# A change to a kernel

A Trainium2 kernel in Tile for eight cores. Each change is traced through the code before it is run; then its result is given, and at the end why.

## The inputs

From the reference program:

~~~python
kernel_name = 'mk_macaron_d1_jaxref_r8_86c20f'
~~~

The reference program's inputs, by name, type and shape, before any split over the cores:

~~~text
L0_attn_x: bfloat16 [4, 512, 512]
L0_attn_Wqkv: bfloat16 [512, 384]
L0_attn_bqkv: bfloat16 [384]
L0_attn_Wo: bfloat16 [128, 512]
L0_attn_bo: bfloat16 [512]
L0_ffn_router_w: bfloat16 [512, 16]
L0_ffn_router_b: bfloat16 [16]
L0_ffn_router_bias: bfloat16 [16]
L0_ffn_ew1: bfloat16 [16, 512, 128]
L0_ffn_eb1: bfloat16 [16, 128]
L0_ffn_ew2: bfloat16 [16, 512, 128]
L0_ffn_eb2: bfloat16 [16, 128]
L0_ffn_ew3: bfloat16 [16, 128, 512]
L0_ffn_eb3: bfloat16 [16, 512]
L0_ffn_sw1: bfloat16 [512, 256]
L0_ffn_sb1: bfloat16 [256]
L0_ffn_sw2: bfloat16 [512, 256]
L0_ffn_sb2: bfloat16 [256]
L0_ffn_sw3: bfloat16 [256, 512]
L0_ffn_sb3: bfloat16 [512]
~~~

## The kernel

This version passes the check below.

~~~python
import concourse.bass as bass
from concourse import mybir
from concourse.libnrt import ArmIdentity, get_dma_mask_from_physical, logical_to_physical_core_id
import ml_dtypes
import numpy as np
BF = mybir.dt.bfloat16
F32 = mybir.dt.float32
U32 = mybir.dt.uint32
ALU = mybir.AluOpType
ACT = mybir.ActivationFunctionType
AX = mybir.AxisListType
ET = mybir.EngineType
CORE = (ET.PE, ET.Activation, ET.DVE)
E = 16
D = 512
NBASE = 4
LEVELS = ((4,), (5,), (6,), (7,), (8, 9), (10, 11), (12, 13, 14, 15))
def input_shard_spec():
    return {"L0_attn_x": (("core_a", "core_b"), "hbm", None)}
def kernel(tc, ins, outs):
    nc = tc.nc
    out = outs[0]
    g = {k[3:]: v for k, v in ins.items()}
    with (
        tc.sbuf_pool(name="const", bufs=1) as cp,
        tc.sbuf_pool(name="work", bufs=2) as wp,
        tc.sbuf_pool(name="big", bufs=1) as bp,
        tc.psum_pool(name="ps", bufs=2) as pp,
        tc.manual_schedule(engines={*CORE, ET.SP}),
    ):
        x0 = [bp.tile([128, D], BF, name=f"x0_{j}") for j in range(2)]
        xv = g["attn_x"][0, :, :].rearrange("(p j) d -> j p d", j=2)
        nc.scalar.preload_act_table_set("natural_log_exp_and_others")
        nc.sync.dma_start(out=x0[0][:], in_=xv[0])
        nc.scalar.dma_start(out=x0[1][:], in_=xv[1])
        rb = cp.tile([128, E], BF, name="rb")
        nc.sync.dma_start(out=rb[:], in_=g["ffn_router_b"][:].partition_broadcast(128))
        rbias = cp.tile([128, E], BF, name="rbias")
        nc.scalar.dma_start(out=rbias[:], in_=g["ffn_router_bias"][:].partition_broadcast(128))
        cst = np.zeros((128, 273), dtype=np.float32)
        cst[:, :128] = np.eye(128)
        cst[:16, 128:144] = np.tril(np.ones((16, 16)))
        cst[:, 144] = np.arange(128)
        cst[:, 145:273] = 2 * np.eye(128)
        ident = cp.tile([128, 273], BF, name="ident")
        nc.sync.dma_start(out=ident[:], in_=nc.inline_tensor(cst.astype(ml_dtypes.bfloat16), name="cst")[:, :])
        rw = cp.tile([128, 4, E], BF, name="rw")
        nc.sync.dma_start(out=rw[:], in_=g["ffn_router_w"][:, :].rearrange("(p k) e -> p k e", k=4))
        sw1 = cp.tile([128, 4, 256], BF, name="sw1")
        sw2 = cp.tile([128, 4, 256], BF, name="sw2")
        sw3 = cp.tile([128, 2, D], BF, name="sw3")
        sb = cp.tile([128, 2, 2], BF, name="sb")
        eb12 = cp.tile([16, 2, 128], BF, name="eb12")
        nc.sync.dma_start(out=eb12[:, 0, :], in_=g["ffn_eb1"][:, :])
        nc.sync.dma_start(out=eb12[:, 1, :], in_=g["ffn_eb2"][:, :])
        nc.sync.dma_start(out=sw1[:], in_=g["ffn_sw1"][:, :].rearrange("(p k) i -> p k i", k=4))
        nc.sync.dma_start(out=sw2[:], in_=g["ffn_sw2"][:, :].rearrange("(p k) i -> p k i", k=4))
        pid_act = nc.scalar.partition_id()
        epsx = cp.tile([128, 1], F32, name="epsx")
        nc.gpsimd.memset(epsx[:], 1e-5)
        epsy = cp.tile([128, 1], F32, name="epsy")
        nc.gpsimd.memset(epsy[:], 4e-5)
        b3 = cp.tile([128, D], BF, name="b3")
        b3e = cp.tile([128, D], BF, name="b3e")
        nc.gpsimd.memset(b3e[:], 0.0)
        rows = cp.tile([128, 384], BF, name="rows")
        wqkv = cp.tile([128, 4, 384], BF, name="wqkv")
        wo = cp.tile([128, D], BF, name="wo")
        bo = cp.tile([128, D], BF, name="bo")
        nc.gpsimd.dma_start(out=sb[:, 0, :], in_=g["ffn_sb1"][:].rearrange("(p k) -> p k", k=2))
        nc.gpsimd.dma_start(out=sb[:, 1, :], in_=g["ffn_sb2"][:].rearrange("(p k) -> p k", k=2))
        ones = cp.tile([128, 512], BF, name="ones")
        nc.vector.memset(ones[:], 1.0)
        gT = cp.tile([128, 256], BF, name="gT")
        inv = cp.tile([128, 128], BF, name="inv")
        nc.vector.memset(inv[:], 1.0 / 128)
        inv2 = cp.tile([128, 128], BF, name="inv2")
        nc.vector.memset(inv2[:], 1.0 / 64)
        gate = cp.tile([128, 2, 128], BF, name="gate")
        nc.vector.memset(gate[:], 0.0)
        nc.vector.memset(gate[:, :, E:E + 1], 1.0)
        mk = cp.tile([128, 2, 128], BF, name="mk")
        nc.vector.memset(mk[:], 0.0)
        w1 = [cp.tile([128, 4, 128], BF, name=f"w1_{s}") for s in range(E)]
        w2 = [cp.tile([128, 4, 128], BF, name=f"w2_{s}") for s in range(E)]
        w3 = [cp.tile([128, D], BF, name=f"w3_{s}") for s in range(E)]
        w3l = bp.tile([128, D], BF, name="w3l")
        hT = {k: bp.tile([128, 256], BF, name="h%s%d" % k) for k in [("s", 0), ("s", 1)] + [("e", i) for i in range(NBASE)]}
        for i in range(NBASE, E):
            hT["e", i] = hT["e", NBASE - 1]
        scale = 128 ** -0.5
        def warm(n):
            wt = pp.tile([128, 512], F32, name="wt", tag="hp", bufs=3)
            for _ in range(n):
                nc.tensor.matmul(wt[:], ones[:, 0:128], ones[:], start=True, stop=True)
        def stats(x, mv):
            st = wp.tile([128, 6], F32, name="st", tag="st")
            nc.vector.bn_stats(st[:], x[:])
            return lambda: nc.vector.bn_aggr(mv, st[:])
        def transpose(tp, xn, dg, ks=range(4)):
            xk = xn[:].rearrange("t (p k) -> t k p", k=4)
            for n, k in enumerate(ks):
                nc.tensor.matmul(tp[:, n, :], xk[:, k, :], dg, start=True, stop=True)
        def layernorm(xt, eps, n0, n1, hooks={}):
            def hook(n):
                if n in hooks:
                    hooks[n]()
            mv = wp.tile([128, 2, 2], F32, name="mv", tag="mv")
            xT = wp.tile([128, 4, 256], BF, name="xT", tag="xT")
            lv = wp.tile([128, 2], F32, name="lv", tag="lv")
            rstd = wp.tile([128, 2], F32, name="rstd", tag="rstd")
            xn = [wp.tile([128, D], BF, name=f"xn{j}", tag=f"xn{j}") for j in range(2)]
            dg = wp.tile([128, 2, 128], BF, name="dg", tag="dg")
            def scale_of(j):
                nc.scalar.activation(lv[:, j:j + 1], mv[:, j, 1:2], ACT.Ln, bias=eps[:])
                hook("Ln%d" % j)
                nc.scalar.activation(rstd[:, j:j + 1], lv[:, j:j + 1], ACT.Exp, scale=-0.5)
            aggr = stats(xt[0], mv[:, 0, :])
            hook("stats")
            aggr()
            hook("aggr0")
            aggr = stats(xt[1], mv[:, 1, :])
            scale_of(0)
            nc.scalar.activation(xn[0][:], xt[0][:], ACT.Identity, bias=mv[:, 0, 0:1], scale=-1.0)
            nc.vector.tensor_scalar(dg[:, 0, :], ident[:, 0:128], rstd[:, 0:1], -1.0, ALU.mult, ALU.mult)
            hook("dg0")
            aggr()
            hook("aggr1")
            scale_of(1)
            nc.vector.tensor_scalar(xn[1][:], xt[1][:], mv[:, 1, 0:1], None, ALU.subtract)
            hook("xn1")
            nc.vector.tensor_scalar(dg[:, 1, :], ident[:, 0:128], rstd[:, 1:2], None, ALU.mult)
            hook("dg1")
            tp = [pp.tile([128, k, 128], F32, name="tp", tag="misc", bufs=3) for k in (4, 2, 2)]
            warm(n0)
            transpose(tp[0], xn[0], dg[:, 0, :])
            nc.scalar.copy(xT[:, :, 0:128], tp[0][:])
            warm(n1)
            for n in range(2):
                transpose(tp[1 + n], xn[1], dg[:, 1, :], (2 * n, 2 * n + 1))
            hook("tp")
            nc.vector.tensor_copy(xT[:, 0:2, 128:256], tp[1][:])
            nc.scalar.copy(xT[:, 2:4, 128:256], tp[2][:])
            hook("end")
            return xT
        order = cp.tile([128, E], U32, name="order")
        sbf = cp.tile([128, 4], F32, name="sbf")
        def sort():
            sl = cp.tile([128, E], F32, name="sl")
            key = cp.tile([128, E], F32, name="key")
            left = cp.tile([128, E], F32, name="left")
            bm = cp.tile([128, 1], F32, name="bm")
            def fetch(s0):
                reg = nc.values_load_multi_w_load_instructions(order[0:1, s0:s0 + 8], engines=[ET.SP], min_val=0, max_val=E - 1,
                                                               skip_runtime_bounds_check_because="indices into a row of 16")[1]
                for i in range(8):
                    e, s = reg[i], s0 + i
                    nc.sync.dma_start(out=w1[s][:], in_=g["ffn_ew1"][bass.ds(e, 1), :, :].rearrange("e (p k) i -> p (e k) i", k=4))
                    nc.sync.dma_start(out=w2[s][:], in_=g["ffn_ew2"][bass.ds(e, 1), :, :].rearrange("e (p k) i -> p (e k) i", k=4))
                    nc.sync.dma_start(out=w3[s][:], in_=g["ffn_ew3"][bass.ds(e, 1), :, :].rearrange("e p d -> p (e d)"))
                    if s == 0:
                        nc.sync.dma_start(out=sw3[:], in_=g["ffn_sw3"][:, :].rearrange("(p k) i -> p k i", k=2))
                    if s == 5:
                        nc.sync.dma_start(out=wqkv[:], in_=g["attn_Wqkv"][:, :].rearrange("(p k) i -> p k i", k=4))
                        nc.sync.dma_start(out=rows[:], in_=g["attn_bqkv"][:].partition_broadcast(128))
                        nc.sync.dma_start(out=wo[:], in_=g["attn_Wo"][:, :])
                        nc.sync.dma_start(out=bo[:], in_=g["attn_bo"][:].partition_broadcast(128))
            def spread():
                nc.vector.tensor_scalar(key[:], rb[:], bm[:], -60.0, ALU.subtract, ALU.max)
            def first():
                nc.vector.max(sl[:, 0:8], key[:])
                nc.vector.max_index(order[:, 0:8], sl[:, 0:8], key[:])
                fetch(0)
                nc.vector.match_replace(left[:], sl[:, 0:8], key[:], -3.0e38)
                nc.vector.max(sl[:, 8:16], left[:])
            def second():
                nc.vector.max_index(order[:, 8:16], sl[:, 8:16], left[:])
                fetch(8)
                nc.vector.tensor_tensor(oh[0:16, 0:16], order[0:16, :], ident[0:16, 144:145].to_broadcast([16, 16]), ALU.is_equal)
            return {
                "stats": lambda: nc.vector.tensor_reduce(bm[:], rb[:], AX.X, ALU.max),
                "aggr0": spread,
                "Ln0": lambda: nc.scalar.activation(key[:], key[:], ACT.Exp, scale=-1.0),
                "dg0": lambda: nc.vector.tensor_scalar(key[:], key[:], 4.5399930e-05, 1.0, ALU.mult, ALU.add),
                "aggr1": lambda: nc.vector.reciprocal(key[:], key[:]),
                "xn1": lambda: nc.vector.tensor_tensor(key[:], key[:], rbias[:], ALU.add),
                "dg1": first,
                "end": second,
            }
        oh = cp.tile([128, 128], BF, name="oh")
        b12 = cp.tile([128, 2, 16], F32, name="b12")
        nc.gpsimd.tensor_copy(oh[:], ident[:, 0:128])
        nc.gpsimd.dma_start(out=b3e[0:16, :], in_=g["ffn_eb3"][:, :])
        nc.gpsimd.dma_start(out=b3e[16:17, :], in_=g["ffn_sb3"][:].unsqueeze(0))
        nc.gpsimd.tensor_copy(sbf[:], sb[:].rearrange("p a k -> p (a k)"))
        def bias_tables():
            bps = pp.tile([128, 2, 16], F32, name="bps", tag="hp", bufs=3)
            for i in range(2):
                nc.tensor.matmul(bps[:, i, :], eb12[:, i, :], oh[0:16, 0:16], start=True, stop=True)
            nc.scalar.copy(b12[:], bps[:])
        FULL, LAST = slice(0, 256), slice(128, 256)
        def ffn(xT, finish=None, fill=None):
            part = slice(0, 128) if finish else FULL
            js = (0,) if finish else (0, 1)
            hs = {}
            def first_layer(kind, i, c=FULL):
                hp = pp.tile([128, 2, 256], F32, name="hp", tag="hp", bufs=3)
                for m in range(2):
                    for k in range(4):
                        if kind == "s":
                            w = (sw1, sw2)[m][:, k, :].rearrange("p (q s) -> p s q", s=2)[:, i, :]
                        else:
                            w = (w1, w2)[m][i][:, k, :]
                        nc.tensor.matmul(hp[:, m, c], w, xT[:, k, c], start=(k == 0), stop=(k == 3))
                hs[kind, i] = (hT[kind, i], sw3[:, i, :] if kind == "s" else w3[i][:])
                return hp
            def silu(hp, b, c=FULL):
                th = wp.tile([128, 256], F32, name="th", tag="th", bufs=4)
                nc.scalar.activation(th[:, c], hp[:, 0, c], ACT.Silu, bias=b)
                return th
            def gate_rows(*slots, js=(0, 1)):
                gb = pp.tile([128, len(slots), 128 * len(js)], F32, name="gb", tag="misc", bufs=3)
                for n, i in enumerate(slots):
                    for q, j in enumerate(js):
                        nc.tensor.matmul(gb[:, n, q * 128:(q + 1) * 128], gate[:, j, i:i + 1].to_broadcast([128, 128]), ident[:, 0:128], start=True, stop=True)
                return [gb[:, n, :] for n in range(len(slots))]
            def combine(i, hp, th, gb, meanwhile=None, c=FULL):
                t = wp.tile([128, 256], F32, name="t", tag="t")
                nc.vector.scalar_tensor_tensor(t[:, c], hp[:, 1, c], b12[:, 1, i:i + 1], th[:, c], ALU.add, ALU.mult)
                if meanwhile:
                    meanwhile()
                nc.vector.tensor_tensor(hT["e", i][:, c], t[:, c], gb if c is LAST else gb[:, c], ALU.mult)
            def project(kind, i, j, a=0, b=D):
                h, w = hs[kind, i]
                nc.tensor.matmul(y[j][:, a:b], h[:, j * 128:(j + 1) * 128], w[:, a:b], start=False, stop=False, skip_group_check=bool(finish))
            def b3_gate(j):
                nc.tensor.matmul(y[j][:], gT[:, j * 128:(j + 1) * 128], b3[:], start=False, stop=False, skip_group_check=bool(finish))
            lp = [pp.tile([128, E], F32, name="lp", tag="misc", bufs=3) for j in range(2)]
            sc = wp.tile([128, 2, E], F32, name="sc", tag="sc")
            i8 = wp.tile([128, 2, 8], U32, name="i8", tag="i8")
            m8 = wp.tile([128, 2, 8], F32, name="m8", tag="m8")
            nmx, ex, sm, rs = ([wp.tile([128, w], F32, name=f"{n}{j}", tag=f"{n}{j}") for j in range(2)]
                                   for n, w in (("nmx", 1), ("ex", E), ("sm", 1), ("rs", 1)))
            for j in range(2):
                for k in range(4):
                    nc.tensor.matmul(lp[j][:], xT[:, k, j * 128:(j + 1) * 128], rw[:, k, :], start=(k == 0), stop=False)
                nc.tensor.matmul(lp[j][:], inv[:], rb[:], start=False, stop=True)
            for j in range(2):
                nc.vector.tensor_reduce(nmx[j][:], lp[j][:], AX.X, ALU.max, negate=True)
            for j in range(2):
                nc.scalar.activation(ex[j][:], lp[j][:], ACT.Exp, bias=nmx[j][:], accum_out=sm[j][:])
            nc.scalar.preload_act_table_set("silu_and_others")
            early = [first_layer("s", 0), first_layer("s", 1)]
            for j in range(2):
                nc.vector.reciprocal(rs[j][:], sm[j][:])
            for j in range(2):
                nc.vector.scalar_tensor_tensor(sc[:, j, :], ex[j][:], rs[j][:], rbias[:], ALU.mult, ALU.add)
            for j in range(2):
                nc.vector.max(m8[:, j, :], sc[:, j, :])
            for j in range(2):
                nc.vector.max_index(i8[:, j, :], m8[:, j, :], sc[:, j, :])
            eq = wp.tile([128, 2, 2, E], BF, name="eq", tag="eq")
            for j in range(2):
                nc.vector.tensor_tensor(eq[:, j, :, :], i8[:, j, 0:2].unsqueeze(2).to_broadcast([128, 2, E]),
                                        order[:].unsqueeze(1).to_broadcast([128, 2, E]), ALU.is_equal)
            ge = wp.tile([128, 2, 2, E], BF, name="ge", tag="ge")
            for j in range(2):
                nc.vector.tensor_tensor(ge[:, j, :, :], eq[:, j, :, :], m8[:, j, 0:2].unsqueeze(2).to_broadcast([128, 2, E]), ALU.mult)
            nc.vector.tensor_tensor(gate[:, :, 0:E], ge[:, :, 0, :], ge[:, :, 1, :], ALU.add)
            nc.vector.tensor_tensor(mk[:, :, 0:E], eq[:, :, 0, :], eq[:, :, 1, :], ALU.add)
            if fill:
                fill()
            if not finish:
                bp3 = pp.tile([128, D], F32, name="bp3", tag="misc", bufs=3)
                nc.tensor.matmul(bp3[:], oh[:], b3e[:], start=True, stop=True)
            hp0 = first_layer("e", 0, part)
            gb0, gb1 = gate_rows(0, 1, js=js)
            gp = pp.tile([128, 288], F32, name="gp", tag="misc", bufs=3)
            for j in range(2):
                nc.tensor.matmul(gp[:, j * 128:(j + 1) * 128], gate[:, j, :], ident[:, 0:128], start=True, stop=True)
            for j in range(2):
                nc.tensor.matmul(gp[:, 256:257], mk[:, j, :], ones[:, 0:1], start=(j == 0), stop=(j == 1))
            u = [silu(early[i], sbf[:, i:i + 1]) for i in range(2)]
            th0 = silu(hp0, b12[:, 0, 0:1], part)
            if not finish:
                nc.scalar.copy(b3[:], bp3[:])
            nc.scalar.copy(gT[:], gp[:, 0:256])
            cb = wp.tile([128, 1], BF, name="cb", tag="cb")
            for i in range(2):
                nc.vector.scalar_tensor_tensor(hT["s", i][:], early[i][:, 1, :], sbf[:, 2 + i:3 + i], u[i][:], ALU.add, ALU.mult)
            nc.vector.tensor_copy(cb[:], gp[:, 256:257])
            hp1 = first_layer("e", 1, part)
            th1 = silu(hp1, b12[:, 0, 1:2], part)
            gb2, gb3 = gate_rows(2, 3)
            ctl = wp.tile([1, 8], U32, name="ctl", tag="ctl")
            def ctl_copy():
                nc.vector.tensor_copy(ctl[:, 0:4], gp[0:1, 276:280])
                nc.vector.tensor_copy(ctl[:, 4:7], gp[0:1, 280:286].rearrange("p (a b) -> p a b", b=2)[:, :, 0])
            combine(0, hp0, th0, gb0, None, part)
            hp2 = first_layer("e", 2, part)
            nc.tensor.matmul(gp[:, 272:288], cb[:].to_broadcast([128, 128]), ident[:, 128:144], start=True, stop=True)
            th2 = silu(hp2, b12[:, 0, 2:3], part)
            combine(1, hp1, th1, gb1, None, part)
            hp3 = first_layer("e", 3)
            th3 = silu(hp3, b12[:, 0, 3:4])
            if not finish:
                nc.scalar.copy(w3l[:], w3[NBASE - 1][:])
            combine(2, hp2, th2, gb2, ctl_copy, part)
            b3_gate(0)
            project("s", 0, 0)
            if not finish:
                b3_gate(1)
                project("s", 1, 0)
                project("s", 0, 1)
                project("s", 1, 1)
            combine(3, hp3, th3, gb3)
            cond = nc.values_load_multi_w_load_instructions(ctl[0:1, 0:7], engines=CORE, min_val=0, max_val=1024,
                                                            skip_runtime_bounds_check_because="token counts")[1]
            def late(i):
                with tc.If(cond[i] > 0):
                    for s_ in LEVELS[i]:
                        hp = first_layer("e", s_)
                        th = silu(hp, b12[:, 0, s_:s_ + 1])
                        gb, = gate_rows(s_)
                        if s_ == LEVELS[i][-1]:
                            nc.scalar.copy(w3l[:], w3[s_][:])
                        combine(s_, hp, th, gb, lambda: [project("e", s_ - 1, j) for j in range(2)])
                    if i + 1 < len(LEVELS):
                        late(i + 1)
            late(0)
            def last(j):
                nc.tensor.matmul(y[j][:], hT["e", NBASE - 1][:, j * 128:(j + 1) * 128], w3l[:], start=False, stop=True, skip_group_check=bool(finish))
            if not finish:
                for j in range(2):
                    for k in range(3):
                        project("e", k, j)
                    last(j)
                return
            for k in (("s", 1), ("e", 0), ("e", 1), ("e", 2)):
                project(*k, 0)
            last(0)
            finish(0)
            gb = gate_rows(0, 1, 2, js=(1,))
            for i in range(3):
                hp = [pp.tile([128, 128], F32, name="hp", tag=tag, bufs=3) for tag in (("hp", "hp"), ("hp", "misc"), ("misc", "hp"))[i]]
                for m in range(2):
                    for k in range(4):
                        nc.tensor.matmul(hp[m][:], (w1, w2)[m][i][:, k, :], xT[:, k, LAST], start=(k == 0), stop=(k == 3))
                th = wp.tile([128, 128], F32, name="thl", tag="thl", bufs=3)
                nc.scalar.activation(th[:], hp[0][:], ACT.Silu, bias=b12[:, 0, i:i + 1])
                t = wp.tile([128, 128], F32, name="tl", tag="tl")
                nc.vector.scalar_tensor_tensor(t[:], hp[1][:], b12[:, 1, i:i + 1], th[:], ALU.add, ALU.mult)
                nc.vector.tensor_tensor(hT["e", i][:, LAST], t[:], gb[i], ALU.mult)
            cols = ((0, D // 2), (D // 2, D))
            def rest(n, *ks):
                a, b = cols[n]
                for k in ks:
                    if k == "b3":
                        nc.tensor.matmul(y[1][:, a:b], gT[:, LAST], b3[:, a:b], start=False, stop=False, skip_group_check=True)
                    elif k == "last":
                        nc.tensor.matmul(y[1][:, a:b], hT["e", NBASE - 1][:, LAST], w3l[:, a:b], start=False, stop=False, skip_group_check=True)
                    else:
                        project(*k, 1, a, b)
            rest(0, "b3", ("s", 0), ("s", 1), "last", ("e", 0), ("e", 1))
            rest(1, "b3", ("s", 0), ("s", 1))
            rest(0, ("e", 2))
            finish(1)
            rest(1, "last", ("e", 0), ("e", 1), ("e", 2))
            finish(2)
        y = [pp.tile([128, D], F32, name=f"y{j}", tag=f"y{j}", bufs=1) for j in range(2)]
        warm(9)
        xT = layernorm(x0, epsx, 0, 0, sort())
        for j in range(2):
            nc.tensor.matmul(y[j][:], ident[:, 145:273], x0[j][:], start=True, stop=False)
        ffn(xT, fill=bias_tables)
        nc.scalar.preload_act_table_set("natural_log_exp_and_others")
        qps = pp.tile([128, 2], F32, name="qps", tag="hp", bufs=3)
        for i in range(2):
            nc.tensor.matmul(qps[:, i:i + 1], rows[:, 128 * i:128 * (i + 1)], inv[:, 0:1], start=True, stop=True)
        qkb = cp.tile([128, 2], F32, name="qkb")
        def qk_bias():
            nc.vector.tensor_scalar(qkb[:, 0:1], qps[:, 0:1], scale, None, ALU.mult)
            nc.vector.tensor_copy(qkb[:, 1:2], qps[:, 1:2])
        xT = layernorm(y, epsy, 4, 2, {"tp": qk_bias})
        qT = bp.tile([128, 256], BF, name="qT")
        kT = [bp.tile([128, 256], BF, name=f"kT{i}") for i in range(2)]
        v = [bp.tile([128, 2, 128], BF, name=f"v{i}") for i in range(2)]
        kp = [pp.tile([128, 128], F32, name="kp", tag="hp", bufs=3) for j in range(2)]
        qp = pp.tile([128, 256], F32, name="qp", tag="hp", bufs=3)
        vp = pp.tile([128, 2, 128], F32, name="vp", tag="misc", bufs=3)
        def heads(out_, m, j):
            for k in range(4):
                nc.tensor.matmul(out_, wqkv[:, k, m * 128:(m + 1) * 128], xT[:, k, j * 128:(j + 1) * 128], start=(k == 0), stop=(k == 3))
        for j in range(2):
            heads(kp[j][:], 1, j)
            heads(qp[:, j * 128:(j + 1) * 128], 0, j)
        for j in range(2):
            nc.tensor.matmul(vp[:, j, :], inv[:], rows[:, 256:384], start=True, stop=False)
            for k in range(4):
                nc.tensor.matmul(vp[:, j, :], xT[:, k, j * 128:(j + 1) * 128], wqkv[:, k, 256:384], start=False, stop=(k == 3))
        nc.scalar.activation(kT[0][:, 0:128], kp[0][:], ACT.Identity, bias=qkb[:, 1:2])
        nc.vector.tensor_scalar(kT[0][:, 128:256], kp[1][:], qkb[:, 1:2], None, ALU.add)
        nc.vector.tensor_scalar(qT[:], qp[:], scale, qkb[:, 0:1], ALU.mult, ALU.add)
        nc.scalar.copy(v[0][:], vp[:])
        pieces = ((0, 0, D), (1, 0, D // 2), (1, D // 2, D))
        gath = [bp.tile([128, 7, b - a], BF, name=f"gath{i}") for i, (j, a, b) in enumerate(pieces)]
        res = [bp.tile([128, D], BF, name=f"res{j}") for j in range(2)]
        pid = nc.sync.partition_id()
        pid_pool = nc.gpsimd.partition_id()
        o = out[:, :, :].rearrange("b (h p j) d -> j (b h) p d", h=2, j=2)
        with tc.collective(replica_groups=[list(range(8))], shared_outs=[kT[1][:], v[1][:]] + [t[:] for t in gath], sems=5) as cc:
            for arm in tc.SwitchCoreId([ET.Pool], n=128):
                me = arm.logical % 8
                peer = logical_to_physical_core_id(arm.logical - me + (me ^ 1), 0)
                mask = get_dma_mask_from_physical(arm.pa.phys, peer)
                for i, t in enumerate((kT, v)):
                    cc.remote_dma(t[1][:], t[0][:], remote_sem=cc.sems[3 + i], pid=peer % 8, routing_id=arm.pa.rid, dma_engine_mask=mask)
                for i, t in enumerate((kT, v)):
                    cc.wait_inc(cc.sems[3 + i], bin(mask).count("1"), acquire=[t[1][:]])
            pT = bp.tile([128, 4, 256], BF, name="pT")
            rsum = wp.tile([128, 2], F32, name="rsum", tag="rsum")
            rinv = wp.tile([128, 2], F32, name="rinv", tag="rinv")
            nmh = wp.tile([128, 2, 2], F32, name="nmh", tag="nmh")
            nm = wp.tile([128, 2], F32, name="nm", tag="nm")
            sp = [pp.tile([128, 512], F32, name="sp", tag="hp", bufs=3) for j in range(2)]
            p = [wp.tile([128, 512], BF, name=f"p{j}", tag=f"p{j}") for j in range(2)]
            tp = [pp.tile([128, 4, 128], BF, name="tp", tag="misc", bufs=3) for j in range(2)]
            def scores(j, h):
                c = slice(h * 256, (h + 1) * 256)
                nc.tensor.matmul(sp[j][:, c], qT[:, j * 128:(j + 1) * 128], kT[h][:], start=True, stop=True)
                nc.vector.tensor_reduce(nmh[:, j, h:h + 1], sp[j][:, c], AX.X, ALU.max, negate=True)
            for j in range(2):
                scores(j, 0)
            for j in range(2):
                scores(j, 1)
                nc.vector.tensor_tensor(nm[:, j:j + 1], nmh[:, j, 0:1], nmh[:, j, 1:2], ALU.min)
                nc.scalar.activation(p[j][:], sp[j][:], ACT.Exp, bias=nm[:, j:j + 1], accum_out=rsum[:, j:j + 1])
            for j in range(2):
                nc.tensor.matmul(y[j][:], inv2[:], bo[:], start=False, stop=False, skip_group_check=True)
            dr = wp.tile([128, 2, 128], BF, name="dr", tag="dr")
            warm(2)
            rr = wp.tile([128, 256], F32, name="rr", tag="rr")
            oT = bp.tile([128, 256], BF, name="oT")
            def row_sums(j):
                rp = pp.tile([128, 128], F32, name="rp", tag="hp", bufs=3)
                nc.tensor.matmul(rp[:], ones[:, 0:128], dr[:, j, :], start=True, stop=True)
                nc.scalar.copy(rr[:, j * 128:(j + 1) * 128], rp[:])
            for j in range(2):
                for k in range(4):
                    nc.tensor.transpose(tp[j][:, k, :], p[j][:, k * 128:(k + 1) * 128], ident[:, 0:128])
                nc.vector.reciprocal(rinv[:, j:j + 1], rsum[:, j:j + 1])
                nc.vector.tensor_scalar(dr[:, j, :], ident[:, 145:273], rinv[:, j:j + 1], None, ALU.mult)
                nc.vector.tensor_copy(pT[:, :, j * 128:(j + 1) * 128], tp[j][:])
                if j == 0:
                    row_sums(0)
            op = [pp.tile([128, 128], F32, name="op", tag="misc", bufs=3) for j in range(2)]
            for j in range(2):
                c = slice(j * 128, (j + 1) * 128)
                for k in range(4):
                    nc.tensor.matmul(op[j][:], v[k // 2][:, k % 2, :], pT[:, k, c], start=(k == 0), stop=(k == 3))
                if j == 0:
                    row_sums(1)
                nc.vector.tensor_tensor(oT[:, c], op[j][:], rr[:, c], ALU.mult)
            for j in range(2):
                nc.tensor.matmul(y[j][:], oT[:, j * 128:(j + 1) * 128], wo[:], start=False, stop=True, skip_group_check=True)
            def finish2(i):
                j, a, b = pieces[i]
                nc.scalar.mul(res[j][:, a:b], y[j][:, a:b], 0.5)
                for arm in tc.SwitchCoreId([ET.Pool], n=128):
                    me = arm.logical % 8
                    base = arm.logical - me
                    root = logical_to_physical_core_id(base, 0)
                    if me:
                        mask = get_dma_mask_from_physical(arm.pa.phys, root)
                        cc.remote_dma(gath[i][:, me - 1, :], res[j][:, a:b], remote_sem=cc.sems[i], pid=root % 8, routing_id=arm.pa.rid, dma_engine_mask=mask)
                    else:
                        n = sum(bin(get_dma_mask_from_physical(logical_to_physical_core_id(base + r, 0), root)).count("1") for r in range(1, 8))
                        cc.wait_inc(cc.sems[i], n, acquire=[gath[i][:]])
                nc.sync.dma_start(out=o[j, 1:8, :, a:b].rearrange("r p f -> p r f"), in_=gath[i][:], cond=(pid == 0))
                if b == D:
                    q, p0 = ((nc.gpsimd, pid_pool), (nc.scalar, pid_act))[j]
                    q.dma_start(out=o[j, 0, :, :], in_=res[j][:], cond=(p0 == 0))
            nc.scalar.copy(w3l[:], w3[NBASE - 1][:])
            xT = layernorm(y, epsy, 5, 1)
            ffn(xT, finish2)
~~~

## The check

Each version is built for the chip and then run in the instruction-level simulator with its race detector on. The run must end, and the outputs must be finite and agree with the reference within bounds. A version can fail by a data race, a semaphore race, a deadlock, NaN or inf, wrong values, a read of memory that it has not written, or a refusal by the build. The simulator fills memory that was never written with NaN and refuses most reads of bytes that still belong to an earlier tile. Tile gives a tile its slot at its first write; tiles of one tag take their slots in the order in which the code first writes them, while other ready work may be reordered; a deadlock over slots is found when the kernel is built. The race detector takes semaphore waits and drains, with what follows from them, as order. Queue order serves between TensorE's matmuls and transposes, except in the row-tile case below; on another engine it does not order a compute instruction's write after an earlier compute instruction's read, whatever the distance. It also counts as data races, when nothing orders them, two engines on one PSUM bank and 32-partition quadrant, reads included; two matmuls from different row tiles of one tiling mode into one bank and quadrant; and two Pool instructions in which different Q7 cores both read or both write the same 16 partitions, the cores being counted from each operand's start partition. A wait on an engine's compute instruction covers its earlier compute instructions. Most reads of SBUF or PSUM bytes last written under another tensor's name are refused, padding included.

## Change 1, to the kernel above

~~~diff
--- before.py
+++ after.py
@@ -61,8 +61,7 @@
         epsy = cp.tile([128, 1], F32, name="epsy")
         nc.gpsimd.memset(epsy[:], 4e-5)
         b3 = cp.tile([128, D], BF, name="b3")
-        b3e = cp.tile([128, D], BF, name="b3e")
-        nc.gpsimd.memset(b3e[:], 0.0)
+        nc.gpsimd.memset(b3[:], 0.0)
         rows = cp.tile([128, 384], BF, name="rows")
         wqkv = cp.tile([128, 4, 384], BF, name="wqkv")
         wo = cp.tile([128, D], BF, name="wo")
@@ -78,7 +77,11 @@
         nc.vector.memset(inv2[:], 1.0 / 64)
         gate = cp.tile([128, 2, 128], BF, name="gate")
         nc.vector.memset(gate[:], 0.0)
-        nc.vector.memset(gate[:, :, E:E + 1], 1.0)
+        gate_e = cp.tile([128, 2, 128], BF, name="gate_e")
+        nc.vector.memset(gate_e[:], 0.0)
+        nc.vector.memset(gate_e[:, :, E:E + 1], 1.0)
+        iota = cp.tile([128, E], U32, name="iota")
+        nc.gpsimd.iota(iota[:], pattern=[[1, E]], base=0, channel_multiplier=0)
         mk = cp.tile([128, 2, 128], BF, name="mk")
         nc.vector.memset(mk[:], 0.0)
         w1 = [cp.tile([128, 4, 128], BF, name=f"w1_{s}") for s in range(E)]
@@ -176,7 +179,7 @@
             def second():
                 nc.vector.max_index(order[:, 8:16], sl[:, 8:16], left[:])
                 fetch(8)
-                nc.vector.tensor_tensor(oh[0:16, 0:16], order[0:16, :], ident[0:16, 144:145].to_broadcast([16, 16]), ALU.is_equal)
+                nc.vector.tensor_tensor(oh[:], order[0:16, :], ident[0:16, 144:145].to_broadcast([16, 16]), ALU.is_equal)
             return {
                 "stats": lambda: nc.vector.tensor_reduce(bm[:], rb[:], AX.X, ALU.max),
                 "aggr0": spread,
@@ -187,16 +190,15 @@
                 "dg1": first,
                 "end": second,
             }
-        oh = cp.tile([128, 128], BF, name="oh")
+        oh = cp.tile([16, 16], BF, name="oh")
         b12 = cp.tile([128, 2, 16], F32, name="b12")
-        nc.gpsimd.tensor_copy(oh[:], ident[:, 0:128])
-        nc.gpsimd.dma_start(out=b3e[0:16, :], in_=g["ffn_eb3"][:, :])
-        nc.gpsimd.dma_start(out=b3e[16:17, :], in_=g["ffn_sb3"][:].unsqueeze(0))
+        nc.gpsimd.dma_start(out=b3[0:16, :], in_=g["ffn_eb3"][:, :])
+        nc.gpsimd.dma_start(out=b3[16:17, :], in_=g["ffn_sb3"][:].unsqueeze(0))
         nc.gpsimd.tensor_copy(sbf[:], sb[:].rearrange("p a k -> p (a k)"))
         def bias_tables():
             bps = pp.tile([128, 2, 16], F32, name="bps", tag="hp", bufs=3)
             for i in range(2):
-                nc.tensor.matmul(bps[:, i, :], eb12[:, i, :], oh[0:16, 0:16], start=True, stop=True)
+                nc.tensor.matmul(bps[:, i, :], eb12[:, i, :], oh[:], start=True, stop=True)
             nc.scalar.copy(b12[:], bps[:])
         FULL, LAST = slice(0, 256), slice(128, 256)
         def ffn(xT, finish=None, fill=None):
@@ -259,6 +261,11 @@
                 nc.vector.max(m8[:, j, :], sc[:, j, :])
             for j in range(2):
                 nc.vector.max_index(i8[:, j, :], m8[:, j, :], sc[:, j, :])
+            eqe = wp.tile([128, 2, 2, E], BF, name="eqe", tag="eqe")
+            nc.gpsimd.tensor_tensor(eqe[:], i8[:, :, 0:2].unsqueeze(3).to_broadcast([128, 2, 2, E]),
+                                    iota[:].unsqueeze(1).unsqueeze(1).to_broadcast([128, 2, 2, E]), ALU.is_equal)
+            nc.gpsimd.tensor_tensor(eqe[:], eqe[:], m8[:, :, 0:2].unsqueeze(3).to_broadcast([128, 2, 2, E]), ALU.mult)
+            nc.gpsimd.tensor_tensor(gate_e[:, :, 0:E], eqe[:, :, 0, :], eqe[:, :, 1, :], ALU.add)
             eq = wp.tile([128, 2, 2, E], BF, name="eq", tag="eq")
             for j in range(2):
                 nc.vector.tensor_tensor(eq[:, j, :, :], i8[:, j, 0:2].unsqueeze(2).to_broadcast([128, 2, E]),
@@ -270,20 +277,15 @@
             nc.vector.tensor_tensor(mk[:, :, 0:E], eq[:, :, 0, :], eq[:, :, 1, :], ALU.add)
             if fill:
                 fill()
-            if not finish:
-                bp3 = pp.tile([128, D], F32, name="bp3", tag="misc", bufs=3)
-                nc.tensor.matmul(bp3[:], oh[:], b3e[:], start=True, stop=True)
             hp0 = first_layer("e", 0, part)
             gb0, gb1 = gate_rows(0, 1, js=js)
             gp = pp.tile([128, 288], F32, name="gp", tag="misc", bufs=3)
             for j in range(2):
-                nc.tensor.matmul(gp[:, j * 128:(j + 1) * 128], gate[:, j, :], ident[:, 0:128], start=True, stop=True)
+                nc.tensor.matmul(gp[:, j * 128:(j + 1) * 128], gate_e[:, j, :], ident[:, 0:128], start=True, stop=True)
             for j in range(2):
                 nc.tensor.matmul(gp[:, 256:257], mk[:, j, :], ones[:, 0:1], start=(j == 0), stop=(j == 1))
             u = [silu(early[i], sbf[:, i:i + 1]) for i in range(2)]
             th0 = silu(hp0, b12[:, 0, 0:1], part)
-            if not finish:
-                nc.scalar.copy(b3[:], bp3[:])
             nc.scalar.copy(gT[:], gp[:, 0:256])
             cb = wp.tile([128, 1], BF, name="cb", tag="cb")
             for i in range(2):
~~~

### Trace

1. The diff in order.
 - b3e goes; Pool now memsets b3 [128, 512] BF directly.
 - gate loses its 1.0 in column 16. New gate_e [128, 2, 128] BF gets two DVE memsets. New iota [128, 16] U32 is written by Pool.
 - second() writes oh[:], now a [16, 16] tile; the identity copy into oh goes.
 - Two Pool DMAs put eb3 and sb3 into b3 rows 0:16 and 16:17.
 - bias_tables reads oh[:].
 - ffn gains tile eqe (tag eqe, 2 buffers) and three Pool tensor_tensor instructions ending in gate_e[:, :, 0:16].
 - bp3 (PSUM tag misc), its matmul and the ScalarE copy into b3 go.
 - The transposing matmuls into gp read gate_e instead of gate.

2. Is b3 fully written before b3_gate reads it? `nc.gpsimd.memset(b3[:], 0.0)` writes all 128 rows. `out=b3[0:16, :]` and `out=b3[16:17, :]` then overwrite rows 0 to 16. Both DMAs overlap the memset's bytes, so Tile's write-after-write tracking makes them wait for it; the two touch disjoint rows. The TensorE read depends on all three writers. Rows 17 to 127 stay zero, so no NaN meets gT. No later write to b3 remains, since `nc.scalar.copy(b3[:], bp3[:])` is gone.

3. Does the arithmetic still mean the same? Formerly b3 = oh.T @ b3e, so row s held the bias of expert order[s], and gate column s held slot s's weight. Now b3 row e is expert e's own bias, so gT row e must hold expert e's weight. i8 comes from `nc.vector.max_index(i8[:, j, :], m8[:, j, :], sc[:, j, :])`; sc is in expert order, since rw and rbias are unsorted. Comparing i8 with iota 0..15 therefore gives expert-numbered columns. For a token with i8 = (5, 11), columns 5 and 11 of gate_e take m8[0] and m8[1]. Column 16 is 1.0, meeting sb3 in row 16. The sum over the contraction is the old one in another order.

4. Does anything still need gate's column 16? gate_rows reads `gate[:, j, i:i + 1]` with i from slots 0 to 15. The only reader of whole gate rows was the gp matmul, which now takes gate_e. mk is separate and untouched, so the token counts at gp column 256 still use sorted slots. That closes it.

5. The [16, 16] oh. The DVE output oh[:] is [16, 16], and the inputs order[0:16, :] and the broadcast of ident column 144 are [16, 16]. All 256 elements are written under that name before bias_tables runs through fill, later in program order. The matmul takes eb12[:, i, :] with 16 partitions and oh[:] with 16 partitions, giving [128, 16] in bps[:, i, :]. The other use, oh with b3e, has been removed with bp3. The closure finds oh because sort() is called only after the tile line. No reader wants rows 16 to 127.

6. Shapes of the new Pool work. i8[:, :, 0:2] is [128, 2, 2]; unsqueeze(3) and broadcast give [128, 2, 2, 16], free steps 8, 1, 0. iota becomes [128, 1, 1, 16] broadcast to [128, 2, 2, 16], free steps 0, 0, 1. eqe is [128, 2, 2, 16], free steps 32, 16, 1. Is three free dimensions too many? The Trainium skill (DVE: scalar operands) names the tensor_tensor layout as three 3-D patterns, and the SBUF page says partitions come from a start address and a channel count apart from the step pairs. So three free dimensions fit. The last add reads eqe[:, :, 0, :] and eqe[:, :, 1, :], both [128, 2, 16], into gate_e[:, :, 0:16], the same shape.

7. Are the operands legal for Pool? i8, iota, m8, eqe and gate_e all come from SBUF pools, so the ban on PSUM for Pool is not touched. U32 values below 16 are exact in fp32 arithmetic, so the comparison gives 0 or 1; bf16 holds both. The multiply rounds m8 to bf16 as the DVE ge path did, and the add has one nonzero addend at most. None of it is an accumulation in low precision.

8. Pool against Pool. The first instruction writes eqe, the second reads and rewrites it in place, the third reads it. Could different Q7 cores share partitions? Every operand starts at partition 0 and spans 128, so core k stays on 16k to 16k+15 in all three. The skill's GPSIMD page warns about a core reading what another core wrote; that does not arise. The in-place write has each element at its own address. Tile also tracks these dependencies and supplies the waits, since the code writes no semaphores here. Pool is absent from the manual_schedule engines, so its work may be reordered, but only within those dependencies.

9. Pool against the others. gate_e's two DVE memsets overlap the Pool add in columns 0:16, so the add waits for DVE. The gp matmuls read gate_e after the Pool write: a cross-engine wait. On the second ffn, the Pool write must wait for the first ffn's TensorE reads of gate_e: tracked as write-after-read. i8, m8 and eqe have two buffers each and only two ffn calls, so no slot is reused. iota is written once, then only read.

10. Slots in misc, three banks. In the first ffn the order is now tp, tp, tp, lp0, lp1, gb01, gp, gb23. lp0 takes tp0's slot, lp1 tp1's, gb01 tp2's, gp lp0's, gb23 lp1's. lp0 and lp1 are released by the max and Exp reads, both issued before. Does gp's matmul, waiting for Pool, block a release? Pool waits only for m8 and i8 on DVE and for iota, none behind gp. The first late gb takes gb01's slot after combine(1). gp keeps its slot until ctl_copy, issued in combine(2), ahead of any late gate. gb01 is [128, 2, 256] F32, 2048 bytes, one bank. No cycle appears.

11. Pool and the collective. In the second ffn the three Pool instructions come after the switch blocks holding the first wait_inc and before finish2's blocks. Their inputs come from DVE, whose y work waits on that exchange, already past. finish2(0) sends res after last(0), which follows gT. So Pool order agrees with the data order on each core. sbf's copy and the sb DMAs are unchanged.

12. SBUF shrinks: b3e (1024 bytes per partition) and most of oh's 256 go; gate_e 512, iota 64 and two eqe of 128 come. No space question remains. The riskiest new access is the gp matmul's read of gate_e after Pool's chain, closed by Tile's tracked dependency and matching partition starts. A small doubt rests on builder acceptance of is_equal with U32 on Pool, against which no line speaks. The forecast is a pass.

Verdict before the run: it passes the check (chance of passing: 84 in 100).

### Result

The version was refused by the build.

~~~text
AssertionError: tensor_tensor on nc.gpsimd: is_equal with in0 dt.uint32, in1 dt.uint32 and out dt.bfloat16 has no Pool-engine datapath: with a floating-point out the Pool engine runs only pow, or add, subtract and mult on floating-point inputs (neuron-cc: NCC_IBIR766 "the Pool engine only supports pow/add/subtract/mult for float TensorTensor", or NCC_IXCG966 / NCC_IXCG083 when in0 is a 32- or 64-bit integer); use nc.vector.tensor_tensor
~~~

## Trying a fix

The build names a Pool `tensor_tensor` whose op is `is_equal`, with uint32 in0 and in1 and a bfloat16 out. That is the first of the three `eqe` instructions the change added: `i8` and `iota` are U32 tiles and `eqe` is BF. With a floating-point out, Pool runs only pow, or add, subtract and mult on floating-point inputs. Exact small integers do not help, since the operation itself has no path there. As a `tensor_tensor`, the comparison must run on an engine that has it. DVE already compares `i8` with the U32 tile `order` into BF `eq`, per half `j`, so the same form with `iota` serves. The two later Pool instructions are mult and add on BF and F32 inputs, which the message allows, so they stay; other `is_equal` lines are on DVE.

~~~diff
--- before.py
+++ after.py
@@ -263,6 +263,7 @@
                 nc.vector.max_index(i8[:, j, :], m8[:, j, :], sc[:, j, :])
             eqe = wp.tile([128, 2, 2, E], BF, name="eqe", tag="eqe")
-            nc.gpsimd.tensor_tensor(eqe[:], i8[:, :, 0:2].unsqueeze(3).to_broadcast([128, 2, 2, E]),
-                                    iota[:].unsqueeze(1).unsqueeze(1).to_broadcast([128, 2, 2, E]), ALU.is_equal)
+            for j in range(2):
+                nc.vector.tensor_tensor(eqe[:, j, :, :], i8[:, j, 0:2].unsqueeze(2).to_broadcast([128, 2, E]),
+                                        iota[:].unsqueeze(1).to_broadcast([128, 2, E]), ALU.is_equal)
             nc.gpsimd.tensor_tensor(eqe[:], eqe[:], m8[:, :, 0:2].unsqueeze(3).to_broadcast([128, 2, 2, E]), ALU.mult)
             nc.gpsimd.tensor_tensor(gate_e[:, :, 0:E], eqe[:, :, 0, :], eqe[:, :, 1, :], ALU.add)
~~~

Both DVE comparisons copy the operand shapes and dtypes of the accepted `eq` lines, and together fill all of `eqe`. Tile then orders the Pool multiply after them. DVE waits only for `i8` and the early `iota`, so no cycle arises, and no tile is added. What remains open is whether the build accepts the Pool multiply with three free dimensions and mixed BF and F32 inputs, which the refusal may have hidden. A pass is likely. Chance of passing: 83 in 100.

The patched version passed the check.

The run confirms that the comparison can stand on DVE and that the two later Pool instructions are accepted as written; the patched version was not run on a chip. The patch cures the fault: the refused operation has left Pool, and `gate_e` gets the same values. It gives up one of the three Pool steps, so each `ffn` call puts two more comparisons into the DVE queue, ahead of the `eq` lines.

## Why change 1 failed

The deciding rule comes from the message: a Pool `tensor_tensor` with a floating-point out has a short list of operations, and a comparison is not among them, whatever its values. Before the change these lines were safe because the only comparison of `i8`, the one with `order`, ran through `nc.vector.tensor_tensor`.

On a chip. The build refuses this version, so no program exists and nothing reaches a chip.

The trace in hindsight. Step 7 went wrong. It asked whether the Pool operands were legal and settled it with "U32 values below 16 are exact in fp32 arithmetic, so the comparison gives 0 or 1; bf16 holds both." The step tests memory and arithmetic, and assumes that Pool has the operation for that dtype combination. Step 12 named the very point, "is_equal with U32 on Pool", and dismissed it with "against which no line speaks", which closes a check on the absence of a rule. Two slips did not bear on the result: step 9 says that both `gate_e` memsets overlap the Pool add in columns 0:16, but the second writes only column 16; and step 10's "Pool waits only for m8 and i8 on DVE and for iota" leaves out the earlier accesses of `gate_e` that step 9 itself lists.

The printed code showed every existing `is_equal` on `nc.vector`, and no `tensor_tensor` on `nc.gpsimd` at all before the change. The exact list of Pool operations for a floating-point out is in the message; for integer inputs the Trainium skill's GPSIMD page gives an exact integer add, with inputs and output all one 32-bit integer dtype. The expert-order arithmetic of step 3 agrees with the patched version, which keeps it and passed.

To carry over. When an elementwise instruction is added on Pool, check the operation together with all input and output dtypes, not only memory and shape: for a `tensor_tensor` with a floating-point output, the message lists only pow, or add, subtract and mult on floating-point inputs.
